# A change to a kernel

A Trainium2 kernel in Tile for eight cores. Each change is traced through the code before it is run; then its result is given, and at the end why.

## The inputs

From the reference program:

~~~python
kernel_name = 'mk_seq_postln_d1_jaxref_r8_88bb48'
~~~

The reference program's inputs, by name, type and shape, before any split over the cores:

~~~text
L0_attn_X: bfloat16 [8, 256, 256]
L0_attn_ln_g: bfloat16 [256]
L0_attn_ln_b: bfloat16 [256]
L0_attn_Wq: bfloat16 [256, 256]
L0_attn_bq: bfloat16 [256]
L0_attn_Wk: bfloat16 [256, 256]
L0_attn_bk: bfloat16 [256]
L0_attn_Wv: bfloat16 [256, 256]
L0_attn_bv: bfloat16 [256]
L0_attn_Wo: bfloat16 [256, 256]
L0_attn_bo: bfloat16 [256]
L0_ffn_gate_w: bfloat16 [64, 256]
L0_ffn_gate_up_proj: bfloat16 [64, 256, 192]
L0_ffn_down_proj: bfloat16 [64, 96, 256]
L0_ffn_shared_gate_w: bfloat16 [192, 256]
L0_ffn_shared_up_w: bfloat16 [192, 256]
L0_ffn_shared_down_w: bfloat16 [256, 192]
~~~

## The kernel

This version passes the check below.

~~~python
import numpy as np
import ml_dtypes
import concourse.bass as bass
from concourse import mybir
BF = mybir.dt.bfloat16
F32 = mybir.dt.float32
F16 = mybir.dt.float16
F32R = mybir.dt.float32r
ALU = mybir.AluOpType
ACTF = mybir.ActivationFunctionType
AX = mybir.AxisListType
CORES = ("core_a", "core_b", "hbm")
EPS = 1e-5
E, CAP, I = 64, 64, 96
EG = 8
def input_shard_spec():
    return {"L0_attn_X": (CORES, None, None), "L0_ffn_gate_up_proj": (CORES, None, None), "L0_ffn_down_proj": (CORES, None, None)}
def _consts():
    a = np.zeros((128, 520), np.float32)
    p = np.arange(128)[:, None]
    f = np.arange(128)[None, :]
    a[:, 0:128] = p == f
    a[:, 128:256] = 1.0
    a[:, 256:384] = np.where(f > p, -1e30, 0.0)
    a[:, 384:512] = np.where(f < p, -1e30, 0.0)
    q = np.arange(128)
    a[:, 512] = (q // 16) % 2 == 0
    a[:, 513] = (q // 16) % 2 == 1
    a[:, 514:516] = 0.25 * a[:, 512:514]
    a[:, 516] = q % 32 == 16
    a[:, 517] = q % 32 == 0
    c = np.zeros((128, 800), np.float32)
    c[:, 0:512] = np.tile(np.repeat(np.arange(64) + 1, 2), 4)[None, :]
    c[:, 512:640] = p < f
    c[:, 640:768] = (p % 8 == f % 8) & (p // 8 < f // 8)
    c[:, 768] = np.arange(128) // 2 + 1
    c[:, 769] = np.arange(128) % 2 == 0
    c[:, 770] = np.arange(128) % 2 == 1
    c[:8, 776:784] = np.arange(8)[:, None] < np.arange(8)[None, :]
    return a.astype(ml_dtypes.bfloat16), c.astype(ml_dtypes.bfloat16)
def kernel(tc, ins, outs):
    nc = tc.nc
    out = outs[0]
    sp, act, dve, pool, pe = nc.sync, nc.scalar, nc.vector, nc.gpsimd, nc.tensor
    ca, cc_ = _consts()
    cadram = nc.inline_tensor(ca, name="kca")
    ccdram = nc.inline_tensor(cc_, name="kcc")
    scr = nc.dram_tensor("pos_scr", [E, 256], BF)
    from contextlib import ExitStack
    with ExitStack() as st:
        sb = st.enter_context(tc.sbuf_pool(name="sb", bufs=1))
        pst = ExitStack()
        ps = pst.enter_context(tc.psum_pool(name="ps", bufs=1))
        st.enter_context(tc.manual_schedule())
        def T(shape, dt, name, **kw):
            return sb.tile(shape, dt, name=name, **kw)
        def PA(k, name):
            return ps.tile([128, 1024], F32, name=name, tag=f"A{k}")
        def PB(k, name):
            return ps.tile([128, 2, 512], F32, name=name, tag=f"B{k}")
        x = T([128, 2, 256], BF, "x")
        sp.dma_start(out=x[:], in_=ins["L0_attn_X"][0].rearrange("(i p) d -> p i d", p=128))
        ca_ = T([128, 520], BF, "ca")
        act.dma_start(out=ca_[:], in_=cadram[:, :])
        ident, ones, maskneg, maskT = (ca_[:, i * 128:(i + 1) * 128] for i in range(4))
        rows = T([1, 6, 256], BF, "rows")
        W = {n: T([128, 2, 256], F32R, n) for n in ("Wq", "Wk", "Wv", "Wo")}
        def ldrow(q, i, n):
            q.dma_start(out=rows[:, i, :], in_=ins["L0_attn_" + n][:].unsqueeze(0))
        def ldw(n):
            pool.dma_start(out=W[n][:], in_=ins["L0_attn_" + n][:, :].rearrange("(k p) d -> p k d", p=128))
        ldrow(sp, 0, "ln_g")
        ldrow(sp, 1, "ln_b")
        warm = T([128, 256], BF, "warm")
        dve.memset(warm[:], 1.0)
        eps_w = T([1, 1], F32, "eps_w")
        dve.memset(eps_w[:], 0.0)
        act.activation(out=eps_w[:], in_=eps_w[:], func=ACTF.Exp)
        ldrow(sp, 4, "bq")
        ldrow(sp, 5, "bk")
        ldrow(sp, 2, "bv")
        ldrow(sp, 3, "bo")
        gw = T([64, 256], BF, "gw")
        sp.dma_start(out=gw[:], in_=ins["L0_ffn_gate_w"][:, :])
        cst = T([128, 800], BF, "cst")
        sp.dma_start(out=cst[:], in_=ccdram[:, :])
        iota, U, Lmat = cst[:, 0:512], cst[:, 512:640], cst[:, 640:768]
        sg = T([96, 2, 256], BF, "sg")
        sp.dma_start(out=sg[:], in_=ins["L0_ffn_shared_gate_w"][:, :].rearrange("(k p) d -> p k d", p=96))
        su = T([96, 2, 256], BF, "su")
        sp.dma_start(out=su[:], in_=ins["L0_ffn_shared_up_w"][:, :].rearrange("(k p) d -> p k d", p=96))
        sd = T([128, 2, 192], BF, "sd")
        sp.dma_start(out=sd[:], in_=ins["L0_ffn_shared_down_w"][:, :].rearrange("(k p) d -> p k d", p=128))
        wgu = T([128, 2 * EG * 192 + 32], BF, "wgu")
        for k in range(2):
            sp.dma_start(out=wgu[:, k * EG * 192:(k + 1) * EG * 192].rearrange("p (e f) -> p e f", e=EG),
                         in_=ins["L0_ffn_gate_up_proj"][:, k * 128:(k + 1) * 128, :].rearrange("e p f -> p e f"))
        wdn = T([96, EG, 256], BF, "wdn")
        sp.dma_start(out=wdn[:], in_=ins["L0_ffn_down_proj"][:, :, :].rearrange("e p f -> p e f"))
        xall = T([128, 8, 2, 256], BF, "xall")
        call = T([8, 64], BF, "call")
        mwall = T([128, 8, 16], BF, "mwall")
        eall = [T([128, 8, 2, 256], BF, f"eall{b}") for b in range(2)]
        fin = [T([128, 8, 256], BF, f"fin{i}") for i in range(2)]
        mhalf = T([128, 2], F32, "mhalf")
        pool.memset(mhalf[:], -0.5)
        pw = T([1, 1], F32, "pw")
        pool.memset(pw[:], 1.0)
        ldw("Wq")
        ldw("Wk")
        ldw("Wv")
        cc = st.enter_context(tc.collective(replica_groups=[list(range(8))], shared_outs=[xall[:], call[:], mwall[:], eall[0][:], eall[1][:], fin[0][:], fin[1][:]], sems=7))
        sem_x, sem_c, sem_m, sem_e0, sem_e1, *sem_f = cc.sems
        def warmup(tile, n):
            for _ in range(n):
                pe.matmul(tile, lhsT=warm[:, 0:128], rhs=warm[:], start=True, stop=True)
        def rstd(mv, rs):
            dve.tensor_scalar(out=mv[:, 1::2], in0=mv[:, 1::2], scalar1=EPS, scalar2=None, op0=ALU.add)
            pool.tensor_tensor(out=rs, in0=mv[:, 1::2], in1=mhalf[:, 0:rs.shape[-1]], op=ALU.pow)
        zt = []
        for k in range(2):
            zt.append(PA(k, f"zt{k}"))
        wu = PB(0, "wu")
        warmup(wu[:, 0, 0:256], 16)
        mv1 = T([128, 2, 2], F32, "mv1")
        rs1 = T([128, 2], F32, "rs1")
        z = [T([128, 256], F32R, f"z{i}") for i in range(2)]
        s6 = T([128, 2, 6], F32, "s6")
        for i in range(2):
            dve.bn_stats(out=s6[:, i], in_=x[:, i, :])
            dve.bn_aggr(out=mv1[:, i], in_=s6[:, i])
        rstd(mv1[:].rearrange("p i t -> p (i t)"), rs1[:])
        idf = T([128, 128], F32R, "idf")
        act.copy(out=idf[:], in_=ident)
        pcb = PB(1, "pc")
        pc = pcb[:, 0, :]
        cols = T([128, 12], F32, "cols")
        kcol = T([128, 6], F32, "kcol")
        dve.tensor_copy(out=kcol[:], in_=ca_[:, 512:518])
        def rowcols(c, i):
            for k in range(2):
                pe.matmul(pc[:, c + k:c + k + 1], lhsT=rows[:, i, k * 128:(k + 1) * 128], rhs=ones[0:1, 0:1], start=True, stop=True)
        for c, i in ((0, 0), (2, 1), (4, 4), (6, 5)):
            rowcols(c, i)
        warmup(wu[:, 0, 0:256], 8)
        dve.tensor_copy(out=cols[:, 0:4], in_=pc[:, 0:4])
        biq = T([128, 2], F32, "biq")
        bik = T([128, 2, 2], F32, "bik")
        dve.tensor_scalar(out=biq[:], in0=pc[:, 4:6], scalar1=0.25, scalar2=None, op0=ALU.mult)
        for r in range(2):
            dve.tensor_scalar(out=bik[:, r], in0=pc[:, 6:8], scalar1=kcol[:, r:r + 1], scalar2=None, op0=ALU.mult)
        dve.tensor_scalar(out=z[0][:], in0=x[:, 0, :], scalar1=mv1[:, 0, 0:1], scalar2=rs1[:, 0:1], op0=ALU.subtract, op1=ALU.mult)
        dve.tensor_scalar(out=z[1][:], in0=x[:, 1, :], scalar1=mv1[:, 1, 0:1], scalar2=rs1[:, 1:2], op0=ALU.subtract, op1=ALU.mult)
        xT = T([128, 2, 256], F32R, "xT")
        for i in range(2):
            for k in range(2):
                pe.transpose(zt[k][:, i * 128:(i + 1) * 128].bitcast(F32R), z[i][:, k * 128:(k + 1) * 128], idf[:])
        warmup(wu[:, 0, 0:256], 8)
        act.activation(out=xT[:, 0, :], in_=zt[0][:, 0:256], func=ACTF.Identity, scale=cols[:, 0:1], bias=cols[:, 2:3])
        dve.tensor_scalar(out=xT[:, 1, :], in0=zt[1][:, 0:256], scalar1=cols[:, 1:2], scalar2=cols[:, 3:4], op0=ALU.mult, op1=ALU.add)
        ldw("Wo")
        nmp = T([128, 4, 2, 128], BF, "nmp")
        pool.memset(nmp[:], 0.0)
        QT = T([128, 2, 256], F32R, "QT")
        KT = [T([128, 256], F32R, f"KT{g}") for g in range(4)]
        P = [T([128, 4, 384], F16, f"P{g}") for g in range(4)]
        ntS = T([128, 4, 2, 128], BF, "ntS")
        va = T([128, 2, 16, 17], F16, "va")
        pool.memset(va[:, :, :, 16:17], 1.0)
        rot = {"A": 0, "B": 0}
        def nxt(l, name):
            t = (PA if l == "A" else PB)(rot[l] % 2, name)
            rot[l] += 1
            return t
        def proj(G):
            pq = nxt("B", "pq")
            for b, n_ in enumerate(("Wq", "Wk")):
                for k in range(2):
                    pe.matmul(pq[:, b, 0:256], lhsT=W[n_][:, k, 128 * G:128 * G + 128], rhs=xT[:, k, :], start=(k == 0), stop=(k == 1))
            act.activation(out=QT[:, G, :], in_=pq[:, 0, 0:256], func=ACTF.Identity, scale=0.25, bias=biq[:, G:G + 1])
            for r in range(2):
                if G == 0:
                    dve.tensor_scalar(out=KT[2 * G + r][:], in0=pq[:, 1, 0:256], scalar1=kcol[:, r:r + 1], scalar2=bik[:, r, G:G + 1], op0=ALU.mult, op1=ALU.add)
                else:
                    act.activation(out=KT[2 * G + r][:], in_=pq[:, 1, 0:256], func=ACTF.Identity, scale=kcol[:, r:r + 1], bias=bik[:, r, G:G + 1])
        nts = {}
        BLK = ((0, 0), (1, 0), (1, 1))
        def diag(s):
            return s.rearrange("p (a b) -> p a b", b=128)[:, 0::2, :]
        def pass1(g, jp, fill=0):
            s = nxt("A", "s1")
            for n in range(fill + 2):
                jj = n % 2
                pe.matmul(diag(s[:, jj * 512:jj * 512 + 384]), lhsT=ident, rhs=maskneg.unsqueeze(1).to_broadcast([128, 2, 128]), start=True, stop=(n < fill))
            for c, (qb, kb) in enumerate(BLK):
                for jj in range(2):
                    r = slice(32 * (2 * jp + jj), 32 * (2 * jp + jj) + 32)
                    pe.matmul(s[:, jj * 512 + c * 128:jj * 512 + (c + 1) * 128], lhsT=QT[r, g // 2, qb * 128:(qb + 1) * 128],
                              rhs=KT[g][r, kb * 128:(kb + 1) * 128], start=False, stop=(c == 2))
            nv = nmp[:].rearrange("p g i (j c) -> p g i j c", j=4)
            for i, (lo, hi_) in enumerate(((0, 128), (128, 384))):
                dve.tensor_reduce(out=nv[:, g, i, 2 * jp:2 * jp + 2, 0:1], in_=heads2(s, lo, hi_), axis=AX.X, op=ALU.max, negate=True)
            nts[g] = s
        def heads2(s, lo, hi_):
            return s[:, 0:768].rearrange("p (a b) -> p a b", b=128)[:, lo // 128::4, :] if hi_ - lo == 128 else s[:, 128:896].rearrange("p (a b) -> p a b", b=256)[:, 0::2, :]
        def addmax(g):
            nt = nts[g][:, 896:1024].bitcast(BF).rearrange("p (i q) -> p i q", i=2)
            for i in range(2):
                pe.transpose(nt[:, i, :], nmp[:, g, i, :], ident)
            act.copy(out=ntS[:, g], in_=nt[:])
        sss = {}
        def pass2a(g):
            ss = sss[g] = [nxt("B", "s2") for _ in range(2)]
            for jp in range(2):
                for jj in range(2):
                    pe.matmul(diag(ss[jp][:, jj, 0:384]), lhsT=ident, rhs=maskT.unsqueeze(1).to_broadcast([128, 2, 128]), start=True, stop=False)
            for c, (qb, kb) in enumerate(BLK):
                for j in range(4):
                    r = slice(32 * j, 32 * j + 32)
                    pe.matmul(ss[j // 2][:, j % 2, c * 128:(c + 1) * 128], lhsT=KT[g][r, kb * 128:(kb + 1) * 128],
                              rhs=QT[r, g // 2, qb * 128:(qb + 1) * 128], start=False, stop=False)
        def pass2b(g):
            ss = sss[g]
            for c, (qb, kb) in enumerate(BLK):
                for j in range(4):
                    r = slice(32 * j, 32 * j + 32)
                    pe.matmul(ss[j // 2][:, j % 2, c * 128:(c + 1) * 128], lhsT=ca_[r, 517:518].to_broadcast([32, 128]),
                              rhs=ntS[r, g, qb, :], start=False, stop=(c == 2))
            for jp in range(2):
                act.activation(out=P[g][:, 2 * jp:2 * jp + 2, :], in_=ss[jp][:, :, 0:384], func=ACTF.Exp)
        def vproj():
            pv = nxt("B", "pv")
            for i in range(2):
                pvi = pv[:, i, 0:256]
                for k in range(2):
                    pe.matmul(pvi, lhsT=xT[:, k, i * 128:(i + 1) * 128], rhs=W["Wv"][:, k, :], start=(k == 0), stop=False)
                pe.matmul(pvi, lhsT=ones[0:1, :], rhs=rows[:, 2, :], start=False, stop=True)
            return pv[:, :, 0:256].rearrange("p i (h d) -> p i h d", d=16)
        def attv(pa, g, i):
            for j in range(4):
                h = 8 * (g // 2) + 2 * j + g % 2
                src = ((0, 0),) if i == 0 else ((1, 0), (2, 1))
                o_ = pa[:, i * 512 + h * 17:i * 512 + h * 17 + 17]
                for n, (c, kt) in enumerate(src):
                    pe.matmul(o_, lhsT=P[g][:, j, c * 128:(c + 1) * 128], rhs=va[:, kt, h, :], start=(n == 0), stop=(n == len(src) - 1))
        proj(0)
        proj(1)
        pass1(0, 0, 4)
        pvv = vproj()
        pass1(0, 1)
        act.copy(out=va[:, :, :, 0:16], in_=pvv)
        for g in range(3):
            pass1(g + 1, 0)
            addmax(g)
            pass2a(g)
            pass1(g + 1, 1)
            pass2b(g)
        pat = nxt("A", "pa")
        for i in range(2):
            attv(pat, 0, i)
        addmax(3)
        for i in range(2):
            attv(pat, 1, i)
        pass2a(3)
        pass2b(3)
        for i in range(2):
            attv(pat, 2, i)
        for i in range(2):
            attv(pat, 3, i)
        av = [T([128, 16, 16], F32R, f"av{i}") for i in range(2)]
        rc = T([128, 2, 16], F32, "rc")
        for i in range(2):
            pa = pat[:, i * 512:i * 512 + 272].rearrange("p (h c) -> p h c", c=17)
            dve.reciprocal(out=rc[:, i].unsqueeze(2), in_=pa[:, :, 16:17])
            dve.tensor_tensor(out=av[i][:], in0=pa[:, :, 0:16], in1=rc[:, i].unsqueeze(2).to_broadcast([128, 16, 16]), op=ALU.mult)
        pst.close()
        ps = st.enter_context(tc.psum_pool(name="ps2", bufs=1, reuse_waits="tile"))
        def P1(tag, name):
            return ps.tile([128, 512], F32, name=name, tag=f"t{tag}")
        tiles = [P1(k, f"first{k}") for k in range(8)]
        aT = [T([128, 2, 128], F32R, f"aT{i}") for i in range(2)]
        ys = T([128, 2, 256], F32R, "ys")
        yT = [T([128, 2, 128], F32R, f"yT{i}") for i in range(2)]
        x1 = T([128, 2, 256], F32R, "x1")
        hi = T([128, 2, 256], BF, "hi")
        mv2 = T([128, 2, 2], F32, "mv2")
        nmu = T([128, 2], F32, "nmu")
        rs2 = T([128, 2], F32, "rs2")
        s62 = T([128, 2, 6], F32, "s62")
        gT = T([128, 2, 64], F32R, "gT")
        sgT = T([128, 2, 192], BF, "sgT")
        suT = T([128, 2, 192], BF, "suT")
        sdT = T([96, 2, 256], BF, "sdT")
        sgb = T([128, 64], F32, "sgb")
        po, at, yt, lg = tiles[2:4], tiles[4:6], tiles[0:2], tiles[4:6]
        for i in range(2):
            pe.matmul(po[i][:, 0:256], lhsT=ones[0:1, :], rhs=rows[:, 3, :], start=True, stop=False)
            pe.matmul(po[i][:, 0:256], lhsT=ident, rhs=x[:, i, :], start=False, stop=False)
        wtb, wt2 = tiles[6][:].bitcast(BF), tiles[7][:].bitcast(BF)
        for k in range(2):
            pe.transpose(wt2[:, k * 64:(k + 1) * 64], gw[:, k * 128:(k + 1) * 128], ident[0:64, 0:64])
        for i in range(2):
            for k in range(2):
                pe.transpose(at[i][:, k * 128:(k + 1) * 128].bitcast(F32R), av[i][:].rearrange("p h d -> p (h d)")[:, k * 128:(k + 1) * 128], idf[:])
        for src, off in ((sg, 0), (su, 384)):
            for k in range(2):
                for m in range(2):
                    c = off + k * 192 + m * 96
                    pe.transpose(wtb[:, c:c + 96], src[:, m, k * 128:(k + 1) * 128], ident[0:96, 0:96])
        act.copy(out=aT[0][:].rearrange("p k t -> p (k t)"), in_=at[0][:, 0:256])
        dve.tensor_copy(out=aT[1][:].rearrange("p k t -> p (k t)"), in_=at[1][:, 0:256])
        dve.tensor_copy(out=gT[:].rearrange("p k e -> p (k e)"), in_=wt2[:, 0:128])
        for i in range(2):
            for k in range(2):
                pe.matmul(po[i][:, 0:256], lhsT=aT[i][:, k, :], rhs=W["Wo"][:, k, :], start=False, stop=(k == 1))
        onr = T([128, 128], F32R, "onr")
        pool.tensor_copy(out=onr[:], in_=ones)
        act.copy(out=ys[:, 0, :], in_=po[0][:, 0:256])
        dve.tensor_copy(out=ys[:, 1, :], in_=po[1][:, 0:256])
        for i in range(2):
            for k in range(2):
                pe.transpose(yt[i][:, k * 128:(k + 1) * 128].bitcast(F32R), ys[:, i, k * 128:(k + 1) * 128], idf[:])
        sgw = P1(7, "sgw")[:, 0:64]
        for k in range(2):
            pe.matmul(sgw, lhsT=onr[:], rhs=gT[:, k, :], start=(k == 0), stop=(k == 1))
        for i in range(2):
            dve.bn_stats(out=s62[:, i], in_=ys[:, i, :].bitcast(F32))
            dve.bn_aggr(out=mv2[:, i], in_=s62[:, i])
            if i == 0:
                dve.tensor_copy(out=yT[1][:].rearrange("p k t -> p (k t)"), in_=yt[1][:, 0:256])
                act.copy(out=yT[0][:].rearrange("p k t -> p (k t)"), in_=yt[0][:, 0:256])
        act.copy(out=sgb[:], in_=sgw)
        dve.tensor_scalar(out=nmu[:], in0=mv2[:, :, 0], scalar1=-1.0, scalar2=None, op0=ALU.mult)
        rstd(mv2[:].rearrange("p i t -> p (i t)"), rs2[:])
        lg = [P1(4 + i, f"lg{i}") for i in range(2)]
        for i in range(2):
            for k in range(2):
                pe.matmul(lg[i][:, 0:64], lhsT=yT[i][:, k, :], rhs=gT[:, k, :], start=(k == 0), stop=(k == 1))
        act.copy(out=sgT[:].rearrange("p k m -> p (k m)"), in_=wtb[:, 0:384])
        act.copy(out=suT[:].rearrange("p k m -> p (k m)"), in_=wtb[:, 384:768])
        wtc = P1(0, "wtc")[:].bitcast(BF)
        for m in range(2):
            for k in range(2):
                c = m * 256 + k * 128
                pe.transpose(wtc[0:96, c:c + 128], sd[:, k, m * 96:(m + 1) * 96], ident)
        mx = T([128, 2, 8], F32, "mx")
        lgc = T([128, 2, 64], F32, "lgc")
        nmx = T([128, 2], F32, "nmx")
        msk = T([128, 2, 64], BF, "msk")
        ex = T([128, 2, 64], F32, "ex")
        sm = T([128, 2], F32, "sm")
        wn = T([128, 2, 64], BF, "wn")
        mwx = T([128, 8, 2, 8], BF, "mwx")
        cn = P1(1, "cn")
        for i in range(2):
            dve.scalar_tensor_tensor(out=lgc[:, i, :], in0=sgb[:], scalar=nmu[:, i:i + 1], in1=lg[i][:, 0:64], op0=ALU.mult, op1=ALU.add)
            dve.max(out=mx[:, i, :], in_=lgc[:, i, :])
            dve.tensor_scalar(out=nmx[:, i:i + 1], in0=mx[:, i, 0:1], scalar1=rs2[:, i:i + 1], scalar2=-1.0, op0=ALU.mult, op1=ALU.mult)
            dve.tensor_scalar(out=msk[:, i, :], in0=lgc[:, i, :], scalar1=mx[:, i, 5:6], scalar2=None, op0=ALU.is_ge)
            act.activation(out=ex[:, i, :], in_=lgc[:, i, :], func=ACTF.Exp, bias=nmx[:, i:i + 1], scale=rs2[:, i:i + 1], accum_out=sm[:, i:i + 1])
            pe.matmul(cn[0:1, 0:64], lhsT=ones[:, 0:1], rhs=msk[:, i, :], start=(i == 0), stop=(i == 1))
        for i in range(2):
            dve.tensor_scalar(out=hi[:, i, :], in0=ys[:, i, :], scalar1=mv2[:, i, 0:1], scalar2=rs2[:, i:i + 1], op0=ALU.subtract, op1=ALU.mult)
        inc_x = cc.remote_dma_broadcast_einops(xall[:].rearrange("p r i d -> p r (i d)"), hi[:].rearrange("p i d -> p (i d)"), remote_sem=sem_x, repeat="R p f -> S p R f")
        for i in range(2):
            dve.reciprocal(out=sm[:, i:i + 1], in_=sm[:, i:i + 1])
            dve.tensor_scalar(out=wn[:, i, :], in0=ex[:, i, :], scalar1=sm[:, i:i + 1], scalar2=1e-30, op0=ALU.mult, op1=ALU.max)
            dve.tensor_tensor(out=mwx[:, :, i, :], in0=wn[:, i, :].rearrange("p (c e) -> p c e", e=8), in1=msk[:, i, :].rearrange("p (c e) -> p c e", e=8), op=ALU.mult)
        act.copy(out=sdT[:].rearrange("p k m -> p (k m)"), in_=wtc[0:96, 0:512])
        inc_m = cc.remote_dma_broadcast_einops(mwall[:], mwx[:].rearrange("p c i e -> p c (i e)"), remote_sem=sem_m, rearrange="R p S f -> S p R f")
        slw = T([1, 1], F32, "slw")
        act.activation(out=slw[:], in_=pw[:], func=ACTF.Silu)
        cnt = T([1, 64], BF, "cnt")
        dve.tensor_copy(out=cnt[:], in_=cn[0:1, 0:64])
        inc_c = cc.remote_dma_broadcast_einops(call[:], cnt[:], remote_sem=sem_c, repeat="R p c -> S (R p) c")
        ppt = P1(7, "pp")
        pp = ppt[:, 0:128].rearrange("p (i e) -> p i e", i=2)
        pe.matmul(pp[:, 0, :], lhsT=U, rhs=msk[:, 0, :], start=True, stop=True)
        pe.matmul(pp[:, 1, :], lhsT=U, rhs=msk[:, 1, :], start=True, stop=False)
        pe.matmul(pp[:, 1, :], lhsT=ones, rhs=msk[:, 0, :], start=False, stop=True)
        posp = T([128, 2, 64], BF, "posp")
        dve.scalar_tensor_tensor(out=posp[:], in0=pp, scalar=1.0, in1=msk[:], op0=ALU.add, op1=ALU.mult)
        pid = dve.partition_id()
        triB = T([8, 128], BF, "triB")
        dve.tensor_copy(out=triB[:], in_=cst[0:8, bass.ds(pid + 776, 1)].to_broadcast([8, 128]))
        parity = T([128, 2], F32, "parity")
        dve.tensor_copy(out=parity[:], in_=cst[:, 769:771])
        slotid = T([128, 1], F32, "slotid")
        dve.tensor_copy(out=slotid[:], in_=cst[:, 768:769])
        hz = T([96, 8, 64, 2], BF, "hz")
        pool.memset(hz[:], 0.0)
        dve.memset(wgu[:, 2 * EG * 192:], 0.0)
        hTp = P1(0, "hTp")[:].bitcast(BF)
        hT = T([128, 2, 256], BF, "hT")
        for k in range(2):
            for i in range(2):
                pe.transpose(hTp[:, k * 256 + i * 128:k * 256 + (i + 1) * 128], hi[:, i, k * 128:(k + 1) * 128], ident)
        act.copy(out=hT[:].rearrange("p k t -> p (k t)"), in_=hTp[:, 0:512])
        gu = [P1(2 + a, f"gu{a}") for a in range(2)]
        for dst, wT in ((gu[0][0:96], sgT), (gu[1][0:96], suT)):
            for m in range(2):
                for k in range(2):
                    pe.matmul(dst[:, m * 256:(m + 1) * 256], lhsT=wT[:, k, m * 96:(m + 1) * 96], rhs=hT[:, k, :], start=(k == 0), stop=(k == 1))
        shid = T([96, 512], BF, "shid")
        shg = T([96, 512], BF, "shg")
        act.activation(out=shg[:], in_=gu[0][0:96, :], func=ACTF.Silu)
        cc.wait_inc(sem_m, inc_m, acquire=[mwall[:]])
        mf = mwall[:].rearrange("p r (i e) -> p (r i) e", e=8)
        ma = T([128, 128], BF, "ma")
        dve.tensor_scalar(out=ma[:], in0=mwall[:].rearrange("p r f -> p (r f)"), scalar1=0.0, scalar2=None, op0=ALU.is_gt)
        tct = P1(6, "tct")
        pe.matmul(tct[:, 0:1], lhsT=ma[:], rhs=ones[:, 0:1], start=True, stop=True)
        tcs = T([128, 1], BF, "tcs")
        dve.tensor_copy(out=tcs[:], in_=tct[:, 0:1])
        palt = P1(7, "palt")
        pal = palt[:, 0:128]
        pe.matmul(pal, lhsT=U, rhs=ma[:], start=True, stop=False)
        pe.matmul(pal, lhsT=tcs[:].to_broadcast([128, 128]), rhs=Lmat, start=False, stop=True)
        pall = T([128, 16, 8], BF, "pall")
        dve.scalar_tensor_tensor(out=pall[:].rearrange("p t e -> p (t e)"), in0=pal, scalar=1.0, in1=ma[:], op0=ALU.add, op1=ALU.mult)
        cc.wait_inc(sem_c, inc_c, acquire=[call[:]])
        bpt = P1(6, "bpt")
        bp = bpt[:, 0:64]
        pe.matmul(bp, lhsT=triB[:], rhs=call[:], start=True, stop=True)
        D = []
        posk = T([128, 2, 64], BF, "posk")
        for t in range(16):
            d = T([128, 4, 64, 2], BF, f"D{t}")
            dve.tensor_tensor(out=d[:], in0=pall[:, t].rearrange("p (j h) -> p j h", h=2).unsqueeze(2).to_broadcast([128, 4, 64, 2]),
                              in1=iota.rearrange("p (j s h) -> p j s h", j=4, h=2), op=ALU.is_equal)
            D.append(d)
            if t == 1:
                gpos = T([128, 2, 64], F32, "gpos")
                dve.tensor_tensor(out=gpos[:], in0=bp.unsqueeze(1).to_broadcast([128, 2, 64]), in1=posp[:], op=ALU.add)
                dve.tensor_tensor(out=posk[:], in0=gpos[:], in1=msk[:], op=ALU.mult)
        dve.tensor_tensor(out=shid[:], in0=shg[:], in1=gu[1][0:96, :], op=ALU.mult)
        for i in range(2):
            dve.tensor_scalar(out=x1[:, i, :], in0=ys[:, i, :], scalar1=mv2[:, i, 0:1], scalar2=rs2[:, i:i + 1], op0=ALU.subtract, op1=ALU.mult)
        cc.wait_inc(sem_x, inc_x, acquire=[xall[:]])
        gx = [P1(4 + k, f"gx{k}") for k in range(2)]
        for t in range(16):
            for k in range(2):
                pe.matmul(gx[k][:], lhsT=xall[:, t // 2, t % 2, k * 128:(k + 1) * 128],
                          rhs=D[t][:].rearrange("p j s h -> p (j s h)"), start=(t == 0), stop=(t == 15))
            if t == 2:
                ptp = P1(6, "ptp")[0:64, 0:128].bitcast(BF)
                for i in range(2):
                    pe.transpose(ptp[:, i * 128:(i + 1) * 128], posk[:, i, :], ident)
                pts = T([64, 256], BF, "pts")
                act.copy(out=pts[:], in_=ptp)
                sp.dma_start(out=scr[:, :], in_=pts[:])
        DT = []
        for c in range(8):
            pb = T([128, 4, 256], BF, f"pb{c}")
            src = scr[c * 8:(c + 1) * 8, :].rearrange("(j h) t -> h j t", h=2)
            for h in range(2):
                sp.dma_start(out=pb[h::2], in_=src[h].unsqueeze(0).to_broadcast([64, 4, 256]))
            DT.append(pb)
        def dtile(c):
            dt_ = T([128, 4, 256], BF, f"DT{c}")
            dve.tensor_scalar(out=dt_[:], in0=DT[c][:], scalar1=slotid[:], scalar2=None, op0=ALU.is_equal)
            DT[c] = dt_
        gxs = T([128, 2, 4, 2, 64], BF, "gxs")
        gxv = [gx[k][:].rearrange("p (j s h) -> p j h s", j=4, h=2) for k in range(2)]
        act.copy(out=gxs[:, 0], in_=gxv[0])
        dve.tensor_copy(out=gxs[:, 1], in_=gxv[1])
        gps, ups = (P1(2 + a, f"gu2{a}")[:].rearrange("p (e s) -> p e s", e=8) for a in range(2))
        def gateup(b):
            for off, dst in ((0, gps), (96, ups)):
                for e in range(4 * b, 4 * b + 4):
                    for k in range(2):
                        c = (k * EG + e) * 192 + off
                        pe.matmul(dst[:, e, :], lhsT=wgu[:, c:c + 128], rhs=gxs[:, k, e // 2, e % 2, :], start=(k == 0), stop=(k == 1))
        sgm = T([96, 8, 64], BF, "sgm")
        eos = [T([128, 2, 256], BF, f"eos{b}") for b in range(2)]
        sem_e, inc_e = (sem_e0, sem_e1), [None, None]
        bwp = P1(6, "bwp")
        bw = bwp[:, 0:8].rearrange("p (j h) -> p j h", h=2)
        bws = T([128, 4], F32, "bws")
        bwt = T([128, 4, 2], F32, "bwt")
        gateup(0)
        gateup(1)
        def slotw(j):
            for t in range(16):
                pe.matmul(bw[:, j, :], lhsT=D[t][:, j].rearrange("p s h -> p (s h)"), rhs=mf[:, t, 2 * j:2 * j + 2], start=(t == 0), stop=(t == 15))
        for b in range(2):
            act.activation(out=sgm[:, 4 * b:4 * b + 4, :], in_=gps[0:96, 4 * b:4 * b + 4, :], func=ACTF.Silu)
        for b in range(2):
            for h in range(2):
                dve.tensor_tensor(out=hz[:, 4 * b + h:4 * b + 4:2, :, h], in0=sgm[:, 4 * b + h:4 * b + 4:2, :], in1=ups[0:96, 4 * b + h:4 * b + 4:2, :], op=ALU.mult)
            slotw(2 * b)
            slotw(2 * b + 1)
            dve.tensor_tensor(out=bwt[:, 2 * b:2 * b + 2], in0=bw[:, 2 * b:2 * b + 2], in1=parity[:].unsqueeze(1).to_broadcast([128, 2, 2]), op=ALU.mult)
            dve.tensor_reduce(out=bws[:, 2 * b:2 * b + 2].unsqueeze(2), in_=bwt[:, 2 * b:2 * b + 2], axis=AX.X, op=ALU.add)
            for jj in range(2):
                eo = P1(4 + jj if b == 0 else 7 - jj, "eo")
                for h in range(2):
                    e = 4 * b + 2 * jj + h
                    pe.matmul(eo[:, 0:256], lhsT=hz[:, e].rearrange("p s h -> p (s h)"), rhs=wdn[:, e, :], start=(h == 0), stop=(h == 1))
                q = 2 * b + jj
                if jj == 0:
                    act.activation(out=eos[b][:, jj, :], in_=eo[:, 0:256], func=ACTF.Copy, scale=bws[:, q:q + 1])
                else:
                    dve.tensor_scalar(out=eos[b][:, jj, :], in0=eo[:, 0:256], scalar1=bws[:, q:q + 1], scalar2=None, op0=ALU.mult)
            inc_e[b] = cc.remote_dma_broadcast_einops(eall[b][:].rearrange("p r j d -> p r (j d)"), eos[b][:].rearrange("p j d -> p (j d)"), remote_sem=sem_e[b], repeat="R p f -> S p R f")
        acc = [P1(i, f"acc{i}")[:, 0:256] for i in range(2)]
        for c in range(8):
            dtile(c)
        for i in range(2):
            pe.matmul(acc[i], lhsT=idf[:], rhs=x1[:, i, :], start=True, stop=False)
            for m in range(2):
                pe.matmul(acc[i], lhsT=shid[:, m * 256 + i * 128:m * 256 + (i + 1) * 128], rhs=sdT[:, m, :], start=False, stop=False)
        for b in range(2):
            cc.wait_inc(sem_e[b], inc_e[b], acquire=[eall[b][:]])
            for i in range(2):
                for c in range(8):
                    for jj in range(2):
                        pe.matmul(acc[i], lhsT=DT[c][:, 2 * b + jj, i * 128:(i + 1) * 128], rhs=eall[b][:, c, jj, :], start=False, stop=(b == 1 and c == 7 and jj == 1))
        o = [T([128, 256], BF, f"o{i}") for i in range(2)]
        mv3 = T([128, 2, 2], F32, "mv3")
        rs3 = T([128, 2], F32, "rs3")
        s63 = T([128, 2, 6], F32, "s63")
        inc_f = [None, None]
        for i in range(2):
            dve.bn_stats(out=s63[:, i], in_=acc[i])
            dve.bn_aggr(out=mv3[:, i], in_=s63[:, i])
            rstd(mv3[:, i], rs3[:, i:i + 1])
            dve.tensor_scalar(out=o[i][:], in0=acc[i], scalar1=mv3[:, i, 0:1], scalar2=rs3[:, i:i + 1], op0=ALU.subtract, op1=ALU.mult)
            inc_f[i] = cc.remote_dma_broadcast_einops(fin[i][:], o[i][:], remote_sem=sem_f[i], repeat="R p f -> S p R f")
        for i in range(2):
            cc.wait_inc(sem_f[i], inc_f[i], acquire=[fin[i][:]])
            (sp, act)[i].dma_start(out=out[:, i * 128:(i + 1) * 128, :].rearrange("r p d -> p r d"), in_=fin[i][:])
~~~

## The check

Each version is built for the chip and then run in the instruction-level simulator with its race detector on. The run must end, and the outputs must be finite and agree with the reference within bounds. A version can fail by a data race, a semaphore race, a deadlock, NaN or inf, wrong values, a read of memory that it has not written, or a refusal by the build. The simulator fills memory that was never written with NaN and refuses most reads of bytes that still belong to an earlier tile. Tile gives a tile its slot at its first write; tiles of one tag take their slots in the order in which the code first writes them, while other ready work may be reordered; a deadlock over slots is found when the kernel is built.

## Change 1, to the kernel above

~~~diff
--- before.py
+++ after.py
@@ -209,25 +209,25 @@
                 pe.transpose(nt[:, i, :], nmp[:, g, i, :], ident)
             act.copy(out=ntS[:, g], in_=nt[:])
         sss = {}
-        def pass2a(g):
-            ss = sss[g] = [nxt("B", "s2") for _ in range(2)]
-            for jp in range(2):
+        def pass2a(g, jp):
+            ss = sss[g, jp] = PB(jp, "s2")
+            for jj in range(2):
+                pe.matmul(diag(ss[:, jj, 0:384]), lhsT=ident, rhs=maskT.unsqueeze(1).to_broadcast([128, 2, 128]), start=True, stop=False)
+            for c, (qb, kb) in enumerate(BLK):
                 for jj in range(2):
-                    pe.matmul(diag(ss[jp][:, jj, 0:384]), lhsT=ident, rhs=maskT.unsqueeze(1).to_broadcast([128, 2, 128]), start=True, stop=False)
+                    j = 2 * jp + jj
+                    r = slice(32 * j, 32 * j + 32)
+                    pe.matmul(ss[:, jj, c * 128:(c + 1) * 128], lhsT=KT[g][r, kb * 128:(kb + 1) * 128],
+                              rhs=QT[r, g // 2, qb * 128:(qb + 1) * 128], start=False, stop=False)
+        def pass2b(g, jp):
+            ss = sss[g, jp]
             for c, (qb, kb) in enumerate(BLK):
-                for j in range(4):
+                for jj in range(2):
+                    j = 2 * jp + jj
                     r = slice(32 * j, 32 * j + 32)
-                    pe.matmul(ss[j // 2][:, j % 2, c * 128:(c + 1) * 128], lhsT=KT[g][r, kb * 128:(kb + 1) * 128],
-                              rhs=QT[r, g // 2, qb * 128:(qb + 1) * 128], start=False, stop=False)
-        def pass2b(g):
-            ss = sss[g]
-            for c, (qb, kb) in enumerate(BLK):
-                for j in range(4):
-                    r = slice(32 * j, 32 * j + 32)
-                    pe.matmul(ss[j // 2][:, j % 2, c * 128:(c + 1) * 128], lhsT=ca_[r, 517:518].to_broadcast([32, 128]),
+                    pe.matmul(ss[:, jj, c * 128:(c + 1) * 128], lhsT=ca_[r, 517:518].to_broadcast([32, 128]),
                               rhs=ntS[r, g, qb, :], start=False, stop=(c == 2))
-            for jp in range(2):
-                act.activation(out=P[g][:, 2 * jp:2 * jp + 2, :], in_=ss[jp][:, :, 0:384], func=ACTF.Exp)
+            act.activation(out=P[g][:, 2 * jp:2 * jp + 2, :], in_=ss[:, :, 0:384], func=ACTF.Exp)
         def vproj():
             pv = nxt("B", "pv")
             for i in range(2):
@@ -249,24 +249,23 @@
         pvv = vproj()
         pass1(0, 1)
         act.copy(out=va[:, :, :, 0:16], in_=pvv)
-        for g in range(3):
-            pass1(g + 1, 0)
+        for g in range(4):
+            if g < 3:
+                pass1(g + 1, 0)
+            else:
+                pat = nxt("A", "pa")
+                for i in range(2):
+                    attv(pat, 0, i)
             addmax(g)
-            pass2a(g)
-            pass1(g + 1, 1)
-            pass2b(g)
-        pat = nxt("A", "pa")
-        for i in range(2):
-            attv(pat, 0, i)
-        addmax(3)
-        for i in range(2):
-            attv(pat, 1, i)
-        pass2a(3)
-        pass2b(3)
-        for i in range(2):
-            attv(pat, 2, i)
-        for i in range(2):
-            attv(pat, 3, i)
+            pass2a(g, 0)
+            pass2a(g, 1)
+            if g < 3:
+                pass1(g + 1, 1)
+            for jp in range(2):
+                pass2b(g, jp)
+        for g in range(1, 4):
+            for i in range(2):
+                attv(pat, g, i)
         av = [T([128, 16, 16], F32R, f"av{i}") for i in range(2)]
         rc = T([128, 2, 16], F32, "rc")
         for i in range(2):
~~~

### Trace

1. Diff by hunk.
 - `pass2a(g)` becomes `pass2a(g, jp)`. The tile comes from `PB(jp, "s2")` instead of `nxt("B", "s2")` and is stored under `sss[g, jp]`. Tags B0/B1, shape [128, 2, 512] fp32, two banks each. Head index is `j = 2 * jp + jj`.
 - `pass2b(g)` becomes `pass2b(g, jp)`, with one Exp per call into `P[g][:, 2*jp:2*jp+2, :]`.
 - The main loop runs g = 0..3. `pat` and `attv(pat, 0, i)` move under g == 3, and `pass1(g+1, 1)` is guarded by `g < 3`.
 - `attv` for groups 1, 2 and 3 moves after the loop, so group 1 now follows `addmax(3)`, `pass2a(3, *)` and `pass2b(3, *)`.

2. B tag order. `wu` takes B0 and `pcb` takes B1 by direct calls. `rot["B"]` starts at 0: `proj(0)` takes B0, `proj(1)` takes B1, `vproj` takes B0, leaving rot at 3. The old code then gave group 0 the pair B1, B0, and every later group the same pair. The new code gives B0, B1. `rot["B"]` has no later user, since no remaining line calls `nxt("B", ...)`, so skipping its increments misplaces nothing.

3. Can the first `s2` on B0 meet a live `pv`? `pv` is last read by `act.copy(out=va[:, :, :, 0:16], in_=pvv)`, issued before the loop. `pass2a(0, 0)` takes B0 afterwards and waits on that copy. The copy needs only the `vproj` matmuls, which are earlier on PE, and earlier ACT work. There is no cycle. B1's previous tile is the `pq` of `proj(1)`, whose readers are `QT[:, 1]`, `KT[2]` and `KT[3]` on ACT, all issued earlier.

4. Middle trip, g = 1. PE order: `pass1(2,0)`, transposes of `addmax(1)`, `pass2a(1,0)` on B0, `pass2a(1,1)` on B1, `pass1(2,1)`, `pass2b(1,0)`, `pass2b(1,1)`. B0 must be free of group 0: its last reader is the Exp in `pass2b(0,0)`, issued in trip 0. B1 waits on the Exp of `pass2b(0,1)`, also trip 0. Those Exps depend on PE instructions of trip 0 only. The old handle `sss[0, 0]` is never used after the new B0 tile is made.

5. A tag order. `rot["A"]`: `pass1(0,0)` A0, `pass1(0,1)` A1, then (1,0) A0, (1,1) A1, (2,0) A0, (2,1) A1, (3,0) A0, (3,1) A1, and `pat` is the ninth call, A0. `addmax(g)` uses `nts[g]`, overwritten by `pass1(g,1)`, hence always A1. At g = 3 `pat` takes A0, whose `pass1(3,0)` tile was read by two DVE reductions in trip 2. `addmax(3)` works in A1, still belonging to `pass1(3,1)`. No collision with `pat`.

6. Does `addmax(3)` see all of `nmp[:, 3]`? `pass1(3,0)` and `pass1(3,1)` both run in trip g = 2 under `if g < 3`. Four heads are written, and the remaining columns were zeroed by `pool.memset(nmp[:], 0.0)`. Complete.

7. Written bits in an `s2` bank. For bank (jp, jj), one matmul with `start=True` writes blocks 0 and 2 through `diag`. By the Trainium skill's PSUM page, `first_mm` clears the whole 2 KiB bank over the written quadrants. Then c = 0 adds onto the mask, c = 1 finds clear bits and overwrites columns 128..255, and c = 2 adds onto the mask. `pass2b` adds the negated maximum to all three. No second `start=True` hits that bank before the Exp: `pass2a(g,1)` is in B1's two banks, and `pass1(g+1,1)` is in A1. The per-bank sequence is the same as before the change.

8. Row tiles. The Trainium skill's PSUM page says two TensorE writes from different row tiles of one tiling mode into one bank × quadrant collide. Is a bank now shared by two row tiles? For jp = 0: j = 0 writes bank jj = 0, j = 1 writes bank jj = 1. For jp = 1: j = 2 and 3 write B1's two banks. Within `pass2a` and `pass2b`, each bank receives 32-row matmuls from exactly one row tile, `r = slice(32*j, 32*j+32)`. The 128-row mask matmul is in another tiling mode than the 32-row matmuls, so it does not form such a pair with them. `lhsT` and `rhs` start at the same partition 32·j in both functions: `KT[g][r, ...]` with `QT[r, ...]`, and `ca_[r, 517:518]` with `ntS[r, ...]`. That question closes for these two functions.

9. ACT against PE in PSUM. Exp(g,0) reads B0's banks while PE runs `pass2b(g,1)` in B1's banks: different banks. Exp(g,1) reads B1 while PE may start `pass1(g+2,0)` in A0. Then `pass2a(g+1,0)` in B0 must await Exp(g,0), by the tile release. Nothing shares a bank unordered.

10. Operand shapes. `ss[:, jj, 0:384]` is 2-D, which `diag` splits into three 128-blocks and takes 0 and 2, giving [128, 2, 128], matching the broadcast mask. Exp input `ss[:, :, 0:384]` is [128, 2, 384], as is `P[g][:, 2*jp:2*jp+2, :]`. For jp = 1 that is heads 2..3. All 384 columns were written in both banks.

11. `attv` moves. At g = 3, `attv(pat, 0, i)` reads `P[0]`, written by both Exps of trip 0. After the loop g = 1, 2, 3 read `P[1]`, `P[2]`, `P[3]`; every `P[g]` is its own tile, never rewritten. Heads h = 8·(g//2) + 2j + g%2 cover 0..15 once. In `pat`, each 17-column output is its own group, opened and closed before the next; a later `start=True` clears bits but leaves the finished data. The interleaved `pass2a(3,*)` and `pass2b(3,*)` use B banks, leaving `pat`'s A0 banks alone.

12. End of the pool. `dve.reciprocal` and the multiply read all 272 columns of each half of `pat` after the last `attv`, and `pst.close()` follows all uses. The second pool waits on those tiles with `reuse_waits="tile"`. The last B readers are the Exps of group 3, on which `attv(pat, 3, i)` depends.

13. Name scope: `pat` is bound in the g == 3 branch, which always executes before its later uses. Callers all pass two arguments to the new functions, and `sss` keys agree.

14. Weighing. No fault was met. The riskiest new access is the first `s2` write to B0, which now directly follows `pv` in the same slot; `act.copy(out=va[:, :, :, 0:16], in_=pvv)`, issued before the loop, closes it. The arithmetic and accumulation order per bank are unchanged, so the forecast is a pass.

Verdict before the run: it passes the check (chance of passing: 95 in 100).

### Result

The version passed the check.

## Why change 1 passed

A near version produced NaN or inf:

~~~text
concourse.bass_interp.WorkerFailure: Worker process crashed during simulation: 1 (exit code 1), 2 (exit code 1), 3 (exit code 1), 4 (exit code 1), 5 (exit code 1), 6 (exit code 1), 7 (exit code 1), 8 (exit code 1)
Worker 1 raised bass_rust.NonfiniteError: P0_237 has 58 nonfinite elements, 0.0885009765625%
(The other workers' errors are in this exception's `raised`, and on stderr.)
~~~

From that version to this one:

~~~diff
--- before.py
+++ after.py
@@ -212,8 +212,6 @@
         def pass2a(g, jp):
             ss = sss[g, jp] = PB(jp, "s2")
-            mask = g == 3
-            if mask:
-                for jj in range(2):
-                    pe.matmul(diag(ss[:, jj, 0:384]), lhsT=ident, rhs=maskT.unsqueeze(1).to_broadcast([128, 2, 128]), start=True, stop=False)
+            for jj in range(2):
+                pe.matmul(diag(ss[:, jj, 0:384]), lhsT=ident, rhs=maskT.unsqueeze(1).to_broadcast([128, 2, 128]), start=True, stop=False)
             for c, (qb, kb) in enumerate(BLK):
                 for jj in range(2):
@@ -221,5 +219,5 @@
                     r = slice(32 * j, 32 * j + 32)
                     pe.matmul(ss[:, jj, c * 128:(c + 1) * 128], lhsT=KT[g][r, kb * 128:(kb + 1) * 128],
-                              rhs=QT[r, g // 2, qb * 128:(qb + 1) * 128], start=(c == 0 and not mask), stop=False)
+                              rhs=QT[r, g // 2, qb * 128:(qb + 1) * 128], start=False, stop=False)
         def pass2b(g, jp):
             ss = sss[g, jp]
@@ -231,9 +229,4 @@
                               rhs=ntS[r, g, qb, :], start=False, stop=(c == 2))
             act.activation(out=P[g][:, 2 * jp:2 * jp + 2, :], in_=ss[:, :, 0:384], func=ACTF.Exp)
-            if g < 3:
-                d = diagP(P[g], jp)
-                pool.affine_select(out=d, in_=d, pattern=[[0, 2], [0, 2], [1, 128]], compare_op=ALU.is_ge, fill=0.0, base=0, channel_multiplier=-1)
-        def diagP(p, jp):
-            return p[:, 2 * jp:2 * jp + 2, :].rearrange("p j (a b) -> p j a b", b=128)[:, :, 0::2, :]
         def vproj():
             pv = nxt("B", "pv")
~~~

The weak place is the Exp into `P[g]`, which is F16. The row maximum from `pass1` is taken after `maskneg`, so it bounds only the allowed keys. A forbidden key can score above it. The line that keeps this right is the `maskT` matmul in `pass2a`: with `start=True` it puts -1e30 into the forbidden half of blocks 0 and 2. The score matmuls, `start=False`, add to it there and overwrite the cleared block 1, by the Trainium skill's PSUM rule. Exp then gives 0 for every forbidden pair.

The near version skipped that matmul for g < 3, let `start=(c == 0 and not mask)` open the bank, and zeroed the forbidden half only afterwards with `pool.affine_select` on `diagP(P[g], jp)`. A forbidden score far enough above the allowed maximum had already left fp16's range. The message names `P0_237`, group 0's tile. 58 elements at 0.0885009765625% means 65536 elements, which is 128·2·2·128, the shape of `d`. The Exp's output would be 128·2·384 = 98304. So the check likely fired on the select's input. The fill would have removed those values, but the simulator rejects nonfinite ones on the way.

The deciding rule comes from the code (mask before Exp, F16 output) and the message. Neither version was run on a chip.

The trace in hindsight. The forecast was right. Step 7 decided it: in each `s2` bank the mask comes first, blocks 0 and 2 add onto it, block 1 overwrites. It did not say that the mask also keeps Exp inside F16, since the maximum covers allowed keys only. Step 14 is false in "which now directly follows `pv` in the same slot" as a new access: before the change group 0 took B1 then B0, as step 2 counts, so `ss[1]` already followed `pv` in B0. The other counts hold on recount: rot B at 3, `pat` as ninth A call, head indices 0..15, 272 columns per half. The pass settles, for the checker, the tag order, the delayed `attv` calls and the hand-over from the first PSUM pool to the second, which the diff leaves as it was. No step rested on left-out lines.

To carry over. When a change touches an attention mask, check that forbidden scores are masked before Exp, not only zeroed after it, if the subtracted maximum covers allowed keys only and the output is fp16.
